# Second-FFN accumulator clearing: zero source, chunking and pacing on the sync queue

A Trainium2 kernel in raw Bass, reviewed for correctness before it was run.

## The reference

~~~python
import numpy as np
import jax
import jax.numpy as jnp
def _softmax(x, axis=-1):
    return jax.nn.softmax(x, axis=axis)
def _gelu(x):
    return jax.nn.gelu(x, approximate=True)
def _silu(x):
    return jax.nn.silu(x)
def _sigmoid(x):
    return jax.nn.sigmoid(x)
def _layernorm(x, axis=-1, eps=1e-05):
    m = jnp.mean(x, axis=axis, keepdims=True)
    v = jnp.var(x, axis=axis, keepdims=True)
    return (x - m) / jnp.sqrt(v + eps)
def _scatter_add(tgt, idx, src, axis=0):
    return tgt.at[idx].add(src)
def _segment_sum(src, seg, n):
    return jax.ops.segment_sum(src, seg, n)
kernel_name = 'mk_macaron_d1_jaxref_r8_3c3bdf'
def setup_inputs(seed: int=0):
    np.random.seed(seed)
    _w = jnp.asarray
    def _L0_attn_setup():
        import jax, jax.numpy as jnp
        import numpy as np
        EMBED_DIM = 256
        NUM_HEADS = 32
        NUM_KV_HEADS = 8
        HEAD_DIM = EMBED_DIM // NUM_HEADS
        KV_REPEAT = NUM_HEADS // NUM_KV_HEADS
        ROPE_BASE = 10000.0
        def rotate_half(x):
            x_even = x[..., ::2]
            x_odd = x[..., 1::2]
            return jnp.stack((-x_odd, x_even), axis=-1).reshape(x.shape)
        def rope_cos_sin(seq_len, dtype, start_pos=0):
            inv_freq = 1.0 / ROPE_BASE ** (jnp.arange(0, HEAD_DIM, 2, dtype=jnp.float32) / HEAD_DIM)
            pos = jnp.arange(start_pos, start_pos + seq_len, dtype=jnp.float32)
            freqs = jnp.outer(pos, inv_freq)
            cos = jnp.repeat(jnp.cos(freqs), 2, axis=-1).astype(dtype)
            sin = jnp.repeat(jnp.sin(freqs), 2, axis=-1).astype(dtype)
            return (cos[None, None], sin[None, None])
        key = jax.random.key(seed)
        ks = jax.random.split(key, 5)
        s = 0.02
        x = jax.random.normal(ks[0], (2, 256, EMBED_DIM), dtype=jnp.float32)
        Wq = jax.random.normal(ks[1], (EMBED_DIM, EMBED_DIM), dtype=jnp.float32) * s
        Wk = jax.random.normal(ks[2], (EMBED_DIM, NUM_KV_HEADS * HEAD_DIM), dtype=jnp.float32) * s
        Wv = jax.random.normal(ks[3], (EMBED_DIM, NUM_KV_HEADS * HEAD_DIM), dtype=jnp.float32) * s
        Wo = jax.random.normal(ks[4], (EMBED_DIM, EMBED_DIM), dtype=jnp.float32) * s
        return {'x': x, 'Wq': Wq, 'bq': jnp.zeros((EMBED_DIM,), jnp.float32), 'Wk': Wk, 'bk': jnp.zeros((NUM_KV_HEADS * HEAD_DIM,), jnp.float32), 'Wv': Wv, 'bv': jnp.zeros((NUM_KV_HEADS * HEAD_DIM,), jnp.float32), 'Wo': Wo, 'bo': jnp.zeros((EMBED_DIM,), jnp.float32)}
    _L0_attn_in = _L0_attn_setup()
    def _L0_ffn_setup():
        import jax, jax.numpy as jnp
        import numpy as np
        TOP_K = 4
        def _silu_and_mul(gu):
            g, u = jnp.split(gu, 2, axis=-1)
            return jax.nn.silu(g) * u
        key = jax.random.key(seed)
        ks = jax.random.split(key, 7)
        H, E, I, Is = (256, 16, 176, 704)
        s = 0.02
        return {'hidden_states': jax.random.normal(ks[0], (4, 128, H), dtype=jnp.float32), 'gate_w': jax.random.normal(ks[1], (E, H), dtype=jnp.float32) * s, 'sgate_w': jax.random.normal(ks[2], (1, H), dtype=jnp.float32) * s, 'w13': jax.random.normal(ks[3], (E, 2 * I, H), dtype=jnp.float32) * s, 'w2': jax.random.normal(ks[4], (E, H, I), dtype=jnp.float32) * s, 'shared_gate_up_w': jax.random.normal(ks[5], (2 * Is, H), dtype=jnp.float32) * s, 'shared_down_w': jax.random.normal(ks[6], (H, Is), dtype=jnp.float32) * s}
    _L0_ffn_in = _L0_ffn_setup()
    _d = {'L0_attn_x': _L0_attn_in['x'], 'L0_attn_Wq': _L0_attn_in['Wq'], 'L0_attn_bq': _L0_attn_in['bq'], 'L0_attn_Wk': _L0_attn_in['Wk'], 'L0_attn_bk': _L0_attn_in['bk'], 'L0_attn_Wv': _L0_attn_in['Wv'], 'L0_attn_bv': _L0_attn_in['bv'], 'L0_attn_Wo': _L0_attn_in['Wo'], 'L0_attn_bo': _L0_attn_in['bo'], 'L0_ffn_gate_w': _L0_ffn_in['gate_w'], 'L0_ffn_sgate_w': _L0_ffn_in['sgate_w'], 'L0_ffn_w13': _L0_ffn_in['w13'], 'L0_ffn_w2': _L0_ffn_in['w2'], 'L0_ffn_shared_gate_up_w': _L0_ffn_in['shared_gate_up_w'], 'L0_ffn_shared_down_w': _L0_ffn_in['shared_down_w']}
    _x0 = _d['L0_attn_x']
    _d['L0_attn_x'] = jax.random.normal(jax.random.fold_in(jax.random.key(seed), 1), (1, 1024, 256), dtype=_x0.dtype)
    del _x0
    return _d
def reference(L0_attn_x, L0_attn_Wq, L0_attn_bq, L0_attn_Wk, L0_attn_bk, L0_attn_Wv, L0_attn_bv, L0_attn_Wo, L0_attn_bo, L0_ffn_gate_w, L0_ffn_sgate_w, L0_ffn_w13, L0_ffn_w2, L0_ffn_shared_gate_up_w, L0_ffn_shared_down_w):
    def _L0_attn_ref(x, Wq, bq, Wk, bk, Wv, bv, Wo, bo):
        import jax, jax.numpy as jnp
        import numpy as np
        EMBED_DIM = 256
        NUM_HEADS = 32
        NUM_KV_HEADS = 8
        HEAD_DIM = EMBED_DIM // NUM_HEADS
        KV_REPEAT = NUM_HEADS // NUM_KV_HEADS
        ROPE_BASE = 10000.0
        def rotate_half(x):
            x_even = x[..., ::2]
            x_odd = x[..., 1::2]
            return jnp.stack((-x_odd, x_even), axis=-1).reshape(x.shape)
        def rope_cos_sin(seq_len, dtype, start_pos=0):
            inv_freq = 1.0 / ROPE_BASE ** (jnp.arange(0, HEAD_DIM, 2, dtype=jnp.float32) / HEAD_DIM)
            pos = jnp.arange(start_pos, start_pos + seq_len, dtype=jnp.float32)
            freqs = jnp.outer(pos, inv_freq)
            cos = jnp.repeat(jnp.cos(freqs), 2, axis=-1).astype(dtype)
            sin = jnp.repeat(jnp.sin(freqs), 2, axis=-1).astype(dtype)
            return (cos[None, None], sin[None, None])
        B, T, C = x.shape
        q = (x @ Wq + bq).reshape(B, T, NUM_HEADS, HEAD_DIM).transpose(0, 2, 1, 3)
        k = (x @ Wk + bk).reshape(B, T, NUM_KV_HEADS, HEAD_DIM).transpose(0, 2, 1, 3)
        v = (x @ Wv + bv).reshape(B, T, NUM_KV_HEADS, HEAD_DIM).transpose(0, 2, 1, 3)
        cos, sin = rope_cos_sin(T, q.dtype, start_pos=0)
        q = q * cos + rotate_half(q) * sin
        k = k * cos + rotate_half(k) * sin
        k_rep = jnp.repeat(k, KV_REPEAT, axis=1)
        v_rep = jnp.repeat(v, KV_REPEAT, axis=1)
        scale = np.sqrt(HEAD_DIM).astype(np.float32)
        scores = jnp.einsum('bhqd,bhkd->bhqk', q, k_rep) / scale
        qpos = jnp.arange(T)[:, None]
        kpos = jnp.arange(T)[None, :]
        scores = jnp.where((kpos > qpos)[None, None], -jnp.inf, scores)
        attn = jax.nn.softmax(scores, axis=-1)
        out = jnp.einsum('bhqk,bhkd->bhqd', attn, v_rep)
        out = out.transpose(0, 2, 1, 3).reshape(B, T, C)
        return out @ Wo + bo
    def _L0_ffn_ref(hidden_states, gate_w, sgate_w, w13, w2, shared_gate_up_w, shared_down_w):
        import jax, jax.numpy as jnp
        import numpy as np
        TOP_K = 4
        def _silu_and_mul(gu):
            g, u = jnp.split(gu, 2, axis=-1)
            return jax.nn.silu(g) * u
        B, S, H = hidden_states.shape
        x = hidden_states.reshape(-1, H)
        E = gate_w.shape[0]
        shared = _silu_and_mul(x @ shared_gate_up_w.T) @ shared_down_w.T
        shared = shared * jax.nn.sigmoid(x @ sgate_w.T)
        router_logits = x @ gate_w.T
        routing_weights = jax.nn.softmax(router_logits.astype(jnp.float32), axis=-1)
        topk_w, topk_ids = jax.lax.top_k(routing_weights, TOP_K)
        def body(acc, ew):
            w13_e, w2_e, e = ew
            coef = jnp.sum(jnp.where(topk_ids == e, topk_w, 0.0), axis=-1)
            h = _silu_and_mul(x @ w13_e.T)
            acc = acc + (h @ w2_e.T).astype(jnp.float32) * coef[:, None]
            return (acc, None)
        init = jnp.zeros((x.shape[0], H), dtype=jnp.float32)
        sparse_out, _ = jax.lax.scan(body, init, (w13, w2, jnp.arange(E)))
        out = shared + sparse_out.astype(x.dtype)
        return out.reshape(B, S, H)
    x = L0_attn_x
    x = x + 0.5 * _L0_ffn_ref(_layernorm(x, axis=-1), L0_ffn_gate_w, L0_ffn_sgate_w, L0_ffn_w13, L0_ffn_w2, L0_ffn_shared_gate_up_w, L0_ffn_shared_down_w)
    x = x + _L0_attn_ref(_layernorm(x, axis=-1), L0_attn_Wq, L0_attn_bq, L0_attn_Wk, L0_attn_bk, L0_attn_Wv, L0_attn_bv, L0_attn_Wo, L0_attn_bo)
    x = x + 0.5 * _L0_ffn_ref(_layernorm(x, axis=-1), L0_ffn_gate_w, L0_ffn_sgate_w, L0_ffn_w13, L0_ffn_w2, L0_ffn_shared_gate_up_w, L0_ffn_shared_down_w)
    return x
_drawn_inputs = setup_inputs
def setup_inputs(seed=0):
    import zlib
    import numpy as np
    out = dict(_drawn_inputs(seed))
    spreads = {'L0_attn_bq': (0.0, 0.8),
     'L0_attn_bk': (0.0, 0.8),
     'L0_attn_bv': (0.0, 0.281),
     'L0_attn_bo': (0.0, 0.1)}
    factors = {'L0_attn_Wq': 8.0,
     'L0_attn_Wk': 8.0,
     'L0_attn_Wv': 5.797,
     'L0_ffn_gate_w': 8.0,
     'L0_ffn_sgate_w': 8.0,
     'L0_ffn_w13': 8.0,
     'L0_ffn_w2': 8.0,
     'L0_ffn_shared_gate_up_w': 4.028,
     'L0_ffn_shared_down_w': 4.031}
    for name, (base, spread) in spreads.items():
        noise = np.random.default_rng([zlib.crc32(name.encode()), seed]).standard_normal(out[name].shape)
        drawn = base * np.exp(spread * noise) if base else spread * noise
        out[name] = jnp.asarray(drawn.astype(out[name].dtype))
    for name, factor in factors.items():
        out[name] = (out[name] * factor).astype(out[name].dtype)
    return out
~~~

## The kernel before

This version passed the check below.

Parts that the change does not touch are left out, as marked.

~~~python
import concourse.bass as bass
from concourse import mybir
from contextlib import ExitStack
F32, F16, BF16, I32 = mybir.dt.float32, mybir.dt.float16, mybir.dt.bfloat16, mybir.dt.int32
ALU, ACT, AX = mybir.AluOpType, mybir.ActivationFunctionType, mybir.AxisListType
P = 128
T, D = 1024, 256
TT = T // P
KC = D // P
NE, FE, FS = 16, 176, 704
TOPK = 4
FEXP = NE * FE
MX = FEXP // P
MT = -(-(FEXP + FS) // P)
FR = FEXP + FS - (MT - 1) * P
assert 2 * FR == P
NS = MT - MX
NX = T * 4 // P + NE - 1
FB = FE - P
WGU = 2 * KC * FE
WE_N = 2 * WGU + 4 * D
OFF_A, OFF_B = 2 * WGU, 2 * WGU + 2 * D
NST = 4
CAP = T + P
XR = D + NE + 16
PACK = 6
NG_E = 4
WC = 3 * D
NG = NE + 1
NC = 2
CH = T // NC
TPC = TT // NC
NP = TT // 2
NH, NKV, HD = 32, 8, 8
GQ = NH // NKV
QW, KW = NH * HD, NKV * HD
QKV = QW + 2 * KW
ROW = 32
GLO = P // ROW
GHI = NKV // GLO
EPS = 1e-5
WS = 64.0
NEG = -1.0e30
SCALE = HD ** -0.5
RING = 3
NA = 3
ORDER = (0, 1, 3, 4, 7, 6, 5, 2)
PLAN = ("111b1c0001b1c000000d0b13b000d00c0130b300d0000300300b30000b30220b000d0020300030d0300030300030022c0030"
# ... lines 49 to 61 left out
UH = NH // GHI
NROT = 4
LN_TILES = (TPC, 2)
LOW_POOL = (0, 1, 2, 3, 4, 5)
OUT_DVE = (3, 6)
LN_BASE = (0, 2, 6)
RINGED = ("pj", "kx", "q1", "m", "q2", "f1", "f2b", "f3")
# ... lines 69 to 75 left out
def attention_schedule():
    PE, DVE, ACTE, POOL = range(4)
# ... lines 78 to 94 left out
    for i, t in enumerate(ORDER):
        for g in range(GHI):
            for kt in range(t + 1):
                streams[3].append(("st", n, 2 * i + g, g, kt, i))
                streams[3] += [("ex", n, pair, 2 * i + g, g, kt, i) for pair in range(2)]
                if last:
                    streams[3].append(("pv",) + last)
# ... lines 102 to 113 left out
    runs_on = {"pj": (PE, DVE), "sp": (ACTE, DVE), "kx": (PE, ACTE), "q1": (PE, ACTE), "m": (PE, DVE),
               "q2": (PE, ACTE), "st": (PE,), "ex": (ACTE,), "pv": (PE,), "o": (ACTE,), "f1": (PE, DVE),
               "f2a": (ACTE, POOL), "f2b": (PE, ACTE), "f3": (PE, DVE), "va": (DVE,), "sd": (ACTE, DVE),
               "nm": (DVE,), "lg": (PE,)}
    def engines(e):
        if e[0] == "mx":
            return (DVE, POOL) if ORDER[e[1] // 2] >= 4 else (POOL,)
        if e[0] == "hl":
            return (ACTE, POOL) if e[1] in LOW_POOL else (ACTE, DVE)
        if e[0] == "tr":
            return (PE, DVE) if e[1] in OUT_DVE else (PE, ACTE)
        return runs_on[e[0]]
    order = []
# ... lines 127 to 136 left out
def expert_spans(m):
    f, out = m * P, []
    while f < (m + 1) * P:
        e, i = divmod(f, FE)
        n = min(FE - i, (m + 1) * P - f)
        out.append((e, i, f - m * P, n))
        f += n
    return out
def build(nc, x_in, w_in, gate_in, qkvo_in, bias_in, rope_in, ident_in, mask_in, out):
    ctx = ExitStack()
    with ctx:
        def sb(name, shape, dt):
            return ctx.enter_context(nc.sbuf_tensor(name, shape, dt))
        def sem(name):
            return ctx.enter_context(nc.semaphore(name))
        psum = ctx.enter_context(nc.psum_tensor("psum", [P, 8 * 512], F32))
        bank = [psum[:, 512 * i:512 * (i + 1)] for i in range(8)]
        xg_dram = nc.dram_tensor("xg_dram", (NE * CAP + P, XR), F32).ap()
        acc_dram = [[nc.dram_tensor(f"acc_dram{f}{a}", (T + P, D), F32).ap() for a in range(NA)] for f in range(2)]
# ... lines 156 to 203 left out
        vals = sb("vals", [P, TT, NKV, 32], F32)
        early = vals[:, :, :, :].rearrange("p t g n -> p (t g n)")[:, 0:(TOPK - 1) * XR]
        early_f = early.rearrange("p (i n) -> p i n", n=XR)
        early_i = early.bitcast(I32).rearrange("p (i n) -> p i n", n=XR)
        early_h = early.bitcast(F16).rearrange("p (i n) -> p i n", n=2 * XR)
        pad_sb = sb("pad_sb", [P, XR], F32)
        pad_f = pad_sb[:, :]
        rot_a = sb("rot_a", [P, NROT, QW + KW], F32)
        maskf = rot_a[:, 0, 0:P]
# ... lines 213 to 218 left out
        begun = qTs[:, 2 * (NX + 1) * NE:4 * (NX + 1) * NE].bitcast(F32).rearrange("p (i e) -> p i e", e=NE)
        zeros = rot_b[:, 0:D]
        m_part = sb("m_part", [P, NH, 2], F32)
        oT = sb("oT", [P, 2, 512], F32)
        whose = oT[:, :, :].rearrange("p a n -> p (a n)")[:, 0:(NX + 1) * NE].rearrange("p (i e) -> p i e", e=NE)
        tab_f = oT[0:1, 1, 256:496].rearrange("p (a n) -> p a n", a=5)
        o_rs = sb("o_rs", [P, 2, GQ, GLO], F32)
        o_tok = sb("o_tok", [P, D], F32)
        slot = o_tok[:, 0:32].bitcast(I32).rearrange("p (t k) -> p t k", t=TT)
        tab_e = o_tok[0:1, 32:32 + (NX + 1) // PACK].bitcast(I32)
        tab_r = o_tok[0:1, 80:128].bitcast(I32)
        tab_p = o_tok[0:1, 128:144].bitcast(I32)
        o_hl = sb("o_hl", [P, 2, D], F16)
        oTT = sb("oTT", [P, 2, KC, P], F16)
        st = sb("st", [P, TT, 6], F32)
        mv = sb("mv", [P, TT, 2], F32)
        sd = sb("sd", [P, TT], F32)
        rs = sb("rs", [P, TT], F32)
        lg = sb("lg", [P, TT, NG], F32)
        mx = sb("mx", [P, TT], F32)
        ex = sb("ex", [P, TT, NG], F32)
        zeros2 = ex[:, :, :].rearrange("p t n -> p (t n)")[:, 0:P]
        den = sb("den", [P, TT, 2], F32)
        rden = sb("rden", [P, TT, 2], F32)
        pr = sb("pr", [P, TT, NE + TOPK], F32)
        top = sb("top", [P, TT, 8], F32)
        rest = sb("rest", [P, TT, NE + TOPK], F32)
        coef = sb("coef", [P, 4], F32)
        add_to = sb("add_to", [P, 8], I32)
        coef_of = sb("coef_of", [P, NE], F32)
        ones = sb("ones", [P, P], F16)
        below = sb("below", [P, P], F16)
        e_row = sb("e_row", [P, NE], F32)
        step128 = sb("step128", [P, TT], F32)
        index = sb("index", [P, NX + 1], F32)
        place = sb("place", [P, PACK], F32)
        s_x = [sem(f"s_x{t}") for t in range(TT)]
        s_const = sem("s_const")
        s_late = sem("s_late")
        s_w = [sem(f"s_w{i}") for i in range(NST)]
        s_dve = sem("s_dve")
        s_pool = sem("s_pool")
        s_iota = sem("s_iota")
# ... lines 262 to 282 left out
        s_tab_p = sem("s_tab_p")
        s_zero = [sem(f"s_zero{f}") for f in range(2)]
        s_token = sem("s_token")
        s_coef = sem("s_coef")
        s_scat = [sem(f"s_scat{i}") for i in range(TOPK)]
        s_pad = sem("s_pad")
        s_laid = sem("s_laid")
        s_gu = [sem(f"s_gu{c}") for c in range(NC)]
        s_sg = [sem(f"s_sg{c}") for c in range(NC)]
        s_v = [sem(f"s_v{c}") for c in range(NC)]
        s_hhi = [sem(f"s_hhi{c}") for c in range(NC)]
        s_hlo = [sem(f"s_hlo{c}") for c in range(NC)]
        s_y = [sem(f"s_y{c}") for c in range(NC)]
        s_shared = sem("s_shared")
        s_xg = [sem(f"s_xg{i}") for i in range(8)]
        s_xgp = sem("s_xgp")
        s_xgT = sem("s_xgT")
        s_gue = sem("s_gue")
        s_sge = sem("s_sge")
        s_he = sem("s_he")
        s_hhie = sem("s_hhie")
        s_hloe = sem("s_hloe")
        s_hp = sem("s_hp")
        s_hTe = sem("s_hTe")
        s_ye = sem("s_ye")
        s_ysb = sem("s_ysb")
        s_add = [sem(f"s_add{i}") for i in range(NA)]
        s_acc_first = [sem(f"s_acc_first{g}") for g in range(NP)]
        s_acc_next = [sem(f"s_acc_next{g}") for g in range(NP)]
        s_acc = [sem(f"s_acc{g}") for g in range(NP)]
        s_zero_src = sem("s_zero_src")
        s_w_zero = sem("s_w_zero")
        s_hagain = sem("s_hagain")
        s_comb = sem("s_comb")
        s_ident = sem("s_ident")
        s_out = sem("s_out")
        s_ready = sem("s_ready")
        s_swap = sem("s_swap")
        s_rot = sem("s_rot")
        s_qkhi = sem("s_qkhi")
        s_qklo = sem("s_qklo")
        s_fill = [sem(f"s_fill{i}") for i in range(RING)]
        s_free = [sem(f"s_free{i}") for i in range(RING)]
        s_m = sem("s_m")
        s_whole = sem("s_whole")
        s_mhi = sem("s_mhi")
        s_st = sem("s_st")
        s_exp = sem("s_exp")
        s_pv = sem("s_pv")
        s_oT = sem("s_oT")
        s_ohi = sem("s_ohi")
        s_olo = sem("s_olo")
        N_CONST, N_LATE = 2 * 16, (2 + GLO) * 16
# ... lines 336 to 350 left out
        def lows_up_to(p):
            own = p in LOW_POOL
            return s_xl[0 if own else 1], 2 * TPC + sum((q in LOW_POOL) == own for q in range(p + 1))
        def transposed_out(eng, p):
            if p in OUT_DVE:
                eng.wait_ge(s_xTd, sum(q in OUT_DVE for q in range(p + 1)))
            else:
                eng.wait_ge(s_xT, 2 * TT + sum(q not in OUT_DVE for q in range(p + 1)))
        def free_of(e):
            return s_free[turn[e] % RING]
        def tile_rows(n, kind):
            s = n % NX
            rows, first = {F32: (row_f, early_f), F16: (row_h, early_h), I32: (row_i, early_i)}[kind]
            return first[:, s, :] if s < TOPK - 1 else rows[:, n % 8, :]
        def adds_up_to(n):
            return 16 * (n // NA + 1)
        def loads_up_to(j):
            return j // NST + 1
        def job_parts(j, part):
# ... lines 370 to 377 left out
            if kind == "P":
                out = []
                for half in range(2):
                    tile = src[:, half * 2 * D:(half + 1) * 2 * D].rearrange("p (u k n) -> p k u n", u=2, k=KC)
                    for e, f, c, n in expert_spans(i + half):
                        to = W_ex[:, e, part * WGU:(part + 1) * WGU].rearrange("p (k u f) -> p k u f", k=KC, u=2)
                        out += [(to[:, k, :, f:f + n], tile[:, k, :, c:c + n]) for k in range(KC)]
                return out
            off = OFF_A if kind == "A" else OFF_B
            at = [(0, P)] if kind == "A" else [(64, FB)] if part else [(0, 64), (64, FB)]
            return [(W_ex[r:r + rows, NG_E * i:NG_E * (i + 1), off + part * D:off + (part + 1) * D],
                     src[0:rows].rearrange("p (e n) -> p e n", e=NG_E)) for r, rows in at]
# ... lines 390 to 397 left out
        def load_job(eng, j):
# ... lines 399 to 406 left out
            elif kind == "P":
                eng.dma_start(to.rearrange("p (m n) -> p m n", m=2),
                              w_in[i:i + 2, :, 0:2 * D].rearrange("m p n -> p m n")).then_inc(done, 16)
            else:
                rows = w_rows[NG_E * i * FE:NG_E * (i + 1) * FE, :].rearrange("(e f) n -> f e n", e=NG_E)
                to = to.rearrange("p (e n) -> p e n", e=NG_E)
                if kind == "A":
                    eng.dma_start(to, rows[0:P]).then_inc(done, 16)
                else:
                    eng.dma_start(to[0:FB], rows[P:FE]).then_inc(done, 16)
        @block.sync
        def _(sp):
            def load_tokens(f, s):
                n = f * NX + s
                if s == 0:
                    sp.wait_ge(s_tab, f + 1)
                    sp.wait_ge(s_pad, 16 * (NE + 1))
                if s < TOPK:
                    sp.wait_ge(s_scat[TOPK - 1 - s], 16 * TT * (f + 1))
                if n >= 8:
                    sp.wait_ge(s_xgp, n - 7)
                    sp.wait_ge(s_coef, n - 7)
                r = sp.value_load(tab_r[0:1, s:s + 1], min_val=0, max_val=NE * CAP)
                sp.dma_start(tile_rows(n, F32), xg_dram[bass.ds(r, P), :]).then_inc(s_xg[n % 8], 16)
            def fill_pads():
                sp.wait_ge(s_pad_src, 1)
                sp.dma_start(xg_dram[NE * CAP:NE * CAP + P, :], pad_f).then_inc(s_pad, 16)
                sp.wait_ge(s_tab_p, 1)
                for e in range(NE):
                    r = sp.value_load(tab_p[0:1, e:e + 1], min_val=0, max_val=NE * CAP - P)
                    sp.dma_start(xg_dram[bass.ds(r, P), :], pad_f).then_inc(s_pad, 16)
            def lay_pads(e):
                sp.dma_start(xg_dram[e * CAP:(e + 1) * CAP, :].rearrange("(j p) d -> p j d", p=P),
                             pad_f.unsqueeze(1).to_broadcast([P, CAP // P, XR])).then_inc(s_laid, 16)
            def clear_first(a):
                sp.dma_start(acc_dram[0][a].rearrange("(t p) d -> p t d", p=P),
                             zeros.unsqueeze(1).to_broadcast([P, TT + 1, D])).then_inc(s_zero[0], 16)
            def clear_second(i):
                a, half = i // 2, slice(i % 2 * P, (i % 2 + 1) * P)
                sp.dma_start(acc_dram[1][a][:, half].rearrange("(t p) d -> p t d", p=P),
                             zeros2.unsqueeze(1).to_broadcast([P, TT + 1, P])).then_inc(s_zero[1], 16)
            def load_sums(f):
                last = f * NX + NX - 1
                sp.wait_ge(s_ye, last + 1)
                for i, n in enumerate((last - 2, last - 1, last)):
                    sp.wait_ge(s_add[n % NA], adds_up_to(n))
                    done = (s_acc_first, s_acc_next, s_acc)[i]
                    for g in range(NP):
                        rows = acc_dram[f][n % NA][g * 2 * P:(g + 1) * 2 * P, :].rearrange("(t p) d -> p t d", p=P)
                        sp.dma_start(acc[(2, 0, 1)[i]][:, 2 * g:2 * g + 2, :], rows).then_inc(done[g], 16)
            xv = x_in.rearrange("(t p) d -> t p d", p=P)
            for t in range(TT):
                sp.dma_start(x_res[:, t, :], xv[t]).then_inc(s_x[t], 16)
                if t == TPC - 1:
                    sp.dma_start(ident[:], ident_in).then_inc(s_const, 16)
                    sp.dma_start(gate_f[:], gate_in).then_inc(s_const, 16)
                if t >= TT - 2:
                    load_job(sp, t - TT + 2)
            for j in range(2, NST):
                load_job(sp, j)
            sp.dma_start(maskf, mask_in[:, 0, :]).then_inc(s_late, 16)
            for gl in range(GLO):
                sp.dma_start(mask_rows_f[ROW * gl:ROW * (gl + 1)],
                             mask_in[:, 0, :].rearrange("(b q) n -> q b n", q=ROW)).then_inc(s_late, 16)
            sp.dma_start(rope[:], rope_in).then_inc(s_late, 16)
            fill_pads()
            ov = out.rearrange("(t p) d -> p t d", p=P)
            for f in range(2):
                if f:
                    sp.wait_ge(s_zero_src, 1)
                    for e in range(NE):
                        sp.wait_ge(s_m, max(e, 1))
                        if e < 2 * NA:
                            clear_second(e)
                        lay_pads(e)
                for s in range(NX):
                    load_tokens(f, s)
                    if f == 0 and 3 <= s < 3 + NA:
                        clear_first(s - 3)
                load_sums(f)
            for g in range(NP):
                pair = slice(2 * g, 2 * g + 2)
                sp.wait_ge(s_comb, NP + g + 1)
                sp.dma_start(ov[:, pair, :], x_res[:, pair, :]).then_inc(s_out, 16)
            sp.wait_ge(s_out, 16 * NP)
        @block.gpsimd
        def _(pool):
            def constants():
                nc.gpsimd.iota(e_row[:], pattern=[[CAP, NE]], base=1, channel_multiplier=0,
                               allow_small_or_imprecise_dtypes=True)
                nc.gpsimd.iota(step128[:], pattern=[[P, TT]], base=0, channel_multiplier=0,
                               allow_small_or_imprecise_dtypes=True)
                nc.gpsimd.iota(index[:], pattern=[[1, NX + 1]], base=0, channel_multiplier=0,
                               allow_small_or_imprecise_dtypes=True)
                for j in range(PACK):
                    nc.gpsimd.memset(place[:, j:j + 1], float(NE ** j))
                nc.gpsimd.memset(ones[:], 1.0)
                nc.gpsimd.memset(zeros, 0.0).then_inc(s_pool, 1)
                pool.wait_ge(s_pool, 1)
                nc.gpsimd.affine_select(out=below[:], in_=ones[:], pattern=[[1, P]], compare_op=ALU.is_gt, fill=0.0,
                                        base=0, channel_multiplier=-1).then_inc(s_iota, 1)
            def attention_tiles(s):
                if s == 18:
                    pool.wait_ge(s_wlo, len(jobs))
                    nc.gpsimd.memset(kT[:, 0:NKV // 2, :].rearrange("p g n -> p (g n)").bitcast(F32), 0.0)
                elif s == 24:
                    nc.gpsimd.memset(kT[:, NKV // 2:NKV, :].rearrange("p g n -> p (g n)").bitcast(F32), 0.0)
                elif s == 28:
                    nc.gpsimd.memset(kaug[:], 0.0)
                    nc.gpsimd.memset(vals[:], 0.0).then_inc(s_pool, 1)
                elif s == 30:
                    nc.gpsimd.memset(zeros2, 0.0).then_inc(s_zero_src, 1)
                elif s == 32:
                    pool.wait_ge(s_pool, 2)
                    nc.gpsimd.memset(kaug[:, :, :, 24:26], -1.0)
                    nc.gpsimd.memset(vals[:, :, :, HD:HD + 1], 1.0).then_inc(s_ready, 1)
            def pad_rows():
                nc.gpsimd.memset(pad_f[:, 0:D + NE], 0.0)
                nc.gpsimd.iota(pad_f[:, D + NE:XR].bitcast(I32), pattern=[[0, XR - D - NE]], base=T,
                               channel_multiplier=1).then_inc(s_pad_src, 1)
            def token_numbers():
                nc.gpsimd.iota(token, pattern=[[P, TT], [0, XR - D - NE]], base=0,
                               channel_multiplier=1).then_inc(s_token, 1)
            def low_parts(r):
                for t in range(TPC):
                    if r == 1 and t == 2:
                        pool.wait_ge(s_comb, NP)
                        nc.gpsimd.memset(qaug[:, :, :, 24:32], 0.0).then_inc(s_ready, 1)
                    pool.wait_ge(s_xh, r * TT + t + 1)
                    nc.gpsimd.tensor_tensor(x_hl[:, t, 1, :], xn[:, t, :], x_hl[:, t, 0, :],
                                            ALU.subtract).then_inc(s_xl[0], 1)
            def scatter(f):
                pool.wait_ge(s_token, f + 1)
                pool.wait_ge(s_slot, f + 1)
                for h in range(2):
                    pool.wait_ge(s_xl[h], low_done[h] if f else TPC)
                if f:
                    pool.wait_ge(s_laid, 16 * NE)
                for k in reversed(range(TOPK)):
                    for t in range(TT):
                        nc.gpsimd.indirect_dma_start(
                            xg_dram, bass.IndirectOffsetOnAxis(ap=slot[:, t, k:k + 1], axis=0),
                            row_f[:, t, :], None).then_inc(s_scat[k], 16)
            def add_up(f, s):
                n = f * NX + s
                pool.wait_ge(s_ysb, n + 1)
                if s == 0:
                    pool.wait_ge(s_zero[f], 32 * NA if f else 16 * NA)
                if n >= NA:
                    pool.wait_ge(s_add[n % NA], adds_up_to(n - NA))
                nc.gpsimd.indirect_dma_start(
                    acc_dram[f][n % NA], bass.IndirectOffsetOnAxis(ap=add_to[:, n % 8:n % 8 + 1], axis=0),
                    y_sb[:, n % 4, :], None, compute_op=ALU.add).then_inc(s_add[n % NA], 16)
            constants()
            token_numbers()
            pad_rows()
            nc.gpsimd.memset(W_ex[:, :, OFF_B + D:WE_N].bitcast(F32), 0.0).then_inc(s_w_zero, 1)
            low_parts(0)
            scatter(0)
            for s in range(NX):
                add_up(0, s)
                attention_tiles(s)
            low_parts(1)
            wholes = highs = 0
            for kind, p in pool_events:
                if kind == "mx":
                    u, t, h = p, ORDER[p // 2], slice(UH * (p % 2), UH * (p % 2 + 1))
                    m_all = m_part[:, h, 0]
                    if t >= 4:
                        wholes += 1
                        pool.wait_ge(s_whole, wholes)
                    else:
                        taken(pool, last_m[u])
                    nc.gpsimd.tensor_copy(qaug[:, t, h, 24], m_all).then_inc(s_mhi, 1)
                    highs += 1
                    pool.wait_ge(s_mhi, highs)
                    nc.gpsimd.tensor_tensor(qaug[:, t, h, 25], m_all, qaug[:, t, h, 24], ALU.subtract).then_inc(s_m, 1)
                elif kind == "f2a":
                    pool.wait_ge(s_ohi, p + 1)
                    nc.gpsimd.tensor_tensor(o_hl[:, 1], o_tok[:], o_hl[:, 0], ALU.subtract).then_inc(s_olo, 1)
                else:
                    pool.wait_ge(s_xh, 2 * TT + p + 1)
                    nc.gpsimd.tensor_tensor(x_hl[:, ORDER[p], 1, :], xn[:, ORDER[p], :], x_hl[:, ORDER[p], 0, :],
                                            ALU.subtract).then_inc(s_xl[0], 1)
            token_numbers()
# ... lines 592 to 595 left out
        def _(act):
# ... lines 597 to 605 left out
            def layer_norm(r):
                def deviation(g):
                    act.wait_ge(s_var, LN_BASE[r] + g + 1)
                    part = slice(g * LN_TILES[r], (g + 1) * LN_TILES[r])
                    nc.scalar.activation(sd[:, part], mv[:, part, 1], ACT.Sqrt).then_inc(s_sd, 1)
                def high_part(t):
# ... lines 612 to 634 left out
            def silu(f, s, c):
                n, rows = f * NS + s, FR if s == NS - 1 else P
                act.wait_ge(s_gu[c], n + 1)
                if n >= 1:
# ... lines 639 to 641 left out
            def high(f, s, c):
                n, rows = f * NS + s, FR if s == NS - 1 else P
                act.wait_ge(s_v[c], n + 1)
                if n >= 2:
                    act.wait_ge(s_y[c], n - 1)
                nc.scalar.activation(hT[0:rows, 0, s % 2, c * CH:(c + 1) * CH], v[0:rows, s % 2, c, :],
                                     ACT.Copy).then_inc(s_hhi[c], 1)
            def tokens_out(n):
                act.wait_ge(s_xgp, n + 1)
                if n >= 2:
                    act.wait_ge(s_gue, n - 1)
                nc.scalar.activation(xgT[:, n % 2, :], x_bank[n % 2][:, 0:256].bitcast(F16),
                                     ACT.Copy).then_inc(s_xgT, 1)
            def silu_expert(n):
                act.wait_ge(s_gue, n + 1)
                if n >= 2:
                    act.wait_ge(s_he, n - 1)
                nc.scalar.activation(sg_e[:, n % 2, :], gu_bank[n % 2][:, 0:FE], ACT.Silu,
                                     scale=1.0 / WS).then_inc(s_sge, 1)
            def high_expert(n):
                act.wait_ge(s_he, n + 1)
                if n >= 2:
                    act.wait_ge(s_hp, n - 1)
                nc.scalar.activation(h_hi[:, n % 2], h_e[:, n % 2, :], ACT.Copy).then_inc(s_hhie, 1)
                nc.scalar.activation(h_again[:, n % 2], h_e[:, n % 2, P:FE], ACT.Copy).then_inc(s_hagain, 1)
            def ffn(f):
                act.wait_ge(s_d, f + 1)
                if f:
                    act.wait_ge(s_zero[1], 32 * NA)
                nc.scalar.activation(ex[:], lg[:], ACT.Exp).then_inc(s_ex, 1)
                for s in range(NS):
                    for c in range(NC):
                        silu(f, s, c)
                        if f == 0:
                            for j in jobs_of_position(s, c):
                                weights_high(j)
                        high(f, s, c)
                for s in range(-1, NX + 2):
                    n = f * NX + s
                    if s + 1 < NX:
                        tokens_out(n + 1)
                    if 0 <= s < NX:
                        silu_expert(n)
                    if 0 <= s < NX:
                        high_expert(n)
                    if f == 0 and s in job_of_tile:
                        weights_high(job_of_tile[s])
            layer_norm(0)
            ffn(0)
            layer_norm(1)
            for e in act_events:
                kind, t = e[0], e[1]
                if kind == "sp":
                    act.wait_ge(s_rot, t + 1)
                    if t == 0:
                        act.wait_ge(s_ready, 2)
                    q = rot_a[:, t % NROT, 0:QW].rearrange("p (h d) -> p h d", d=HD).unsqueeze(2)
                    k = rot_a[:, t % NROT, QW:QW + KW].rearrange("p (h d) -> p h d", d=HD).unsqueeze(2)
                    nc.scalar.activation(qaug[:, t].rearrange("p h (a d) -> p h a d", d=HD)[:, :, 0:4:2, :],
                                         q.to_broadcast([P, NH, 2, HD]), ACT.Copy)
                    nc.scalar.activation(kaug[:, t].rearrange("p h (a d) -> p h a d", d=HD)[:, :, 0:2, :],
                                         k.to_broadcast([P, NKV, 2, HD]), ACT.Copy).then_inc(s_qkhi, 1)
                elif kind == "kx":
                    ps = filled(act, e)[:, 0:P].bitcast(F16).rearrange("p (a n) -> p a n", a=GHI)
                    for g in range(GLO):
                        rows = slice(ROW * g, ROW * (g + 1))
                        ins = nc.scalar.activation(kT[rows, g:NKV:GLO, t * P:(t + 1) * P], ps[rows], ACT.Copy)
                    ins.then_inc(free_of(e), 1)
                elif kind == "sd":
                    act.wait_ge(s_var, LN_BASE[2] + t + 1)
                    part = slice(0, TT) if t == 0 else slice(ORDER[-1], ORDER[-1] + 1)
                    nc.scalar.activation(sd[:, part], mv[:, part, 1], ACT.Sqrt).then_inc(s_sd, 1)
                elif kind == "hl":
# ... lines 715 to 724 left out
                elif kind == "q2":
                    ps = filled(act, e)[:, 0:GQ * P // 2].bitcast(F16)
                    nc.scalar.activation(qT2[:, t % 4].rearrange("p a n -> p (a n)"), ps,
                                         ACT.Copy).then_inc(free_of(e), 1)
                elif kind == "ex":
                    n, pair = e[1], e[2]
                    act.wait_ge(s_st, 2 * n + pair + 1)
# ... lines 732 to 752 left out
        def _(dve):
# ... lines 754 to 758 left out
            def layer_norm(r):
                size = LN_TILES[r]
                def statistics(g):
                    tiles = range(g * size, (g + 1) * size)
                    for t in tiles:
                        if r == 0:
                            dve.wait_ge(s_x[t], 16)
                        else:
                            dve.wait_ge(s_comb, g + 1)
                        ins = nc.vector.bn_stats(st[:, t, :], x_res[:, t, :])
# ... lines 769 to 774 left out
                def normalise(t):
                    if t % size == 0:
                        g = t // size
                        dve.wait_ge(s_sd, LN_BASE[r] + g + 1)
                        part = slice(t, t + size)
                        link(nc.vector.reciprocal(rs[:, part], sd[:, part]))
                    nc.vector.tensor_scalar(xn[:, t, :], x_res[:, t, :], mv[:, t, 0:1], rs[:, t:t + 1],
# ... lines 782 to 813 left out
            def router(f):
# ... lines 815 to 818 left out
                nc.vector.tensor_tensor(lg[:, :, 0:NE], lg[:, :, 0:NE],
                                        mx[:, :].unsqueeze(2).to_broadcast([P, TT, NE]), ALU.subtract)
                nc.vector.tensor_scalar(lg[:, :, NE:NG], lg[:, :, NE:NG], -1.0, None, ALU.mult).then_inc(s_d, 1)
                nc.vector.memset(sel[:, TT, :], 0.0)
                dve.wait_ge(s_ex, f + 1)
                nc.vector.tensor_reduce(den[:, :, 0:1], ex[:, :, 0:NE], axis=AX.X, op=ALU.add)
                link(nc.vector.tensor_scalar(den[:, :, 1:2], ex[:, :, NE:NG], 1.0, None, ALU.add))
                link(nc.vector.reciprocal(rden[:], den[:]))
                link(nc.vector.tensor_tensor(pr[:, :, 0:NE], ex[:, :, 0:NE],
                                             rden[:, :, 0:1].to_broadcast([P, TT, NE]), ALU.mult))
                for t in range(TT):
                    ins = nc.vector.max(top[:, t, :], pr[:, t, :])
                link(ins)
                link(nc.vector.memset(top[:, :, TOPK:8], -1.0))
                for t in range(TT):
                    ins = nc.vector.match_replace(out=rest[:, t, :], in_to_replace=top[:, t, :],
# ... lines 835 to 842 left out
            def chosen(keys, offset):
                at = rank[:, 0:TT * NE].rearrange("p (t e) -> p t e", t=TT)
                link(nc.vector.tensor_tensor(keys, at, offset.unsqueeze(1).to_broadcast([P, TT, NE]), ALU.add))
                link(nc.vector.scalar_tensor_tensor(out=keys, in0=rest[:, :, 0:NE], scalar=0.0, in1=keys,
                                                    op0=ALU.is_lt, op1=ALU.mult))
            def slots(f):
# ... lines 849 to 857 left out
                link(ins)
                nc.vector.tensor_scalar(slot[:], key8[:, :, 0:TOPK], -1.0, None, ALU.add).then_inc(s_slot, 1)
            def tables(f, piece):
                count, nx = rank[:, TT * NE:(TT + 1) * NE], NX + 1
                numbers = index[:].unsqueeze(2).to_broadcast([P, nx, NE])
                if piece == 1:
                    link(nc.vector.tensor_scalar(tab_f[:, 3, 0:NE], e_row[0:1], -1.0, None, ALU.add))
                    if f == 0:
                        nc.vector.tensor_tensor(tab_p, tab_f[:, 3, 0:NE], count[0:1], ALU.add).then_inc(s_tab_p, 1)
                    link(nc.vector.tensor_tensor(over, count.unsqueeze(2).to_broadcast([P, NE, TT]),
                                                 step128[:].unsqueeze(1).to_broadcast([P, NE, TT]), ALU.is_gt))
                    link(nc.vector.tensor_reduce(tiles_e, over, axis=AX.X, op=ALU.add))
                    link(nc.vector.tensor_scalar(tiles_e, tiles_e, 1.0, None, ALU.max))
                    link(nc.vector.tensor_tensor_scan(ends, ones[:, 0:NE], tiles_e, 0.0, ALU.mult, ALU.add))
                    link(nc.vector.tensor_tensor(starts, ends, tiles_e, ALU.subtract))
                elif piece == 2:
                    nc.vector.tensor_tensor(past, numbers, ends.unsqueeze(1).to_broadcast([P, nx, NE]), ALU.is_ge)
                    link(nc.vector.tensor_tensor(begun, numbers, starts.unsqueeze(1).to_broadcast([P, nx, NE]),
                                                 ALU.is_ge))
                elif piece == 3:
                    link(nc.vector.tensor_tensor(whose, begun, past, ALU.subtract))
                    nc.vector.tensor_reduce(tab_f[:, 4, 0:nx], past[0:1], axis=AX.X, op=ALU.add)
                    link(nc.vector.tensor_tensor(begun[0:1], past[0:1],
                                                 tiles_e[0:1].unsqueeze(1).to_broadcast([1, nx, NE]), ALU.mult))
                else:
                    nc.vector.tensor_reduce(tab_f[:, 1, 0:nx], begun[0:1], axis=AX.X, op=ALU.add)
                    link(nc.vector.tensor_scalar(tab_f[:, 0, 0:nx], tab_f[:, 4, 0:nx], NE - 1.0, None, ALU.min))
                    numbers = tab_f[:, 0, 0:nx].rearrange("p (i j) -> p i j", j=PACK)
                    link(nc.vector.tensor_tensor(numbers, numbers, place[0:1].unsqueeze(1)
                                                 .to_broadcast([1, nx // PACK, PACK]), ALU.mult))
                    link(nc.vector.tensor_reduce(tab_f[:, 3, 0:nx // PACK], numbers, axis=AX.X, op=ALU.add))
# ... lines 889 to 937 left out
            def coefficient(f, s):
                n = f * NX + s
                dve.wait_ge(s_xg[n % 8], 16 * (n // 8 + 1))
                if n >= 8:
                    dve.wait_ge(s_add[(n - 8) % NA], adds_up_to(n - 8))
                nc.vector.tensor_copy(add_to[:, n % 8:n % 8 + 1], tile_rows(n, I32)[:, D + NE:D + NE + 1])
                nc.vector.scalar_tensor_tensor(out=coef_of[:], in0=tile_rows(n, F32)[:, D:D + NE], scalar=1.0,
                                               in1=whose[:, s, :], op0=ALU.mult, op1=ALU.mult,
                                               accum_out=coef[:, n % 4:n % 4 + 1]).then_inc(s_coef, 1)
            def result_out(n):
                dve.wait_ge(s_ye, n + 1)
                dve.wait_ge(s_coef, n + 1)
                if n >= 4:
                    dve.wait_ge(s_add[(n - 4) % NA], adds_up_to(n - 4))
                nc.vector.tensor_scalar(y_sb[:, n % 4, :], y_bank[n % 2][:, 0:D], coef[:, n % 4:n % 4 + 1], None,
                                        ALU.mult).then_inc(s_ysb, 1)
# ... lines 954 to 1414 left out
def program_and_arrays(np, bacc, x, Wq, bq, Wk, bk, Wv, bv, Wo, bo, gate_w, sgate_w, w13, w2, sgu, sdn):
# ... lines 1416 to 1436 left out
    sign = np.tile(np.array([-1.0, 1.0], f32), HD // 2)
# ... lines 1438 to 1445 left out
    aps = [nc.dram_tensor(k, a.shape, F32, kind="ExternalInput").ap() for k, a in arrays.items()]
    out = nc.dram_tensor("out_dram", (T, D), F32, kind="ExternalOutput").ap()
# ... lines 1448 to 1450 left out
~~~

## The change

The three DRAM accumulators of the second FFN are now cleared from the all-zero part of `pad_f`, so the separate `zeros2` view of `ex`, its Pool memset and ScalarE's wait before the second softmax all go away. Clearing is cut into nine DMAs of three 128-row blocks each. They are issued after the pad rows are laid and paced by the progress of the second token scatter, so that the clears interleave with the scatter DMAs instead of delaying the pads. The first accumulate of the second FFN waits for all nine.

~~~diff
--- before.py
+++ after.py
@@ -236,9 +236,8 @@
         rs = sb("rs", [P, TT], F32)
         lg = sb("lg", [P, TT, NG], F32)
         mx = sb("mx", [P, TT], F32)
         ex = sb("ex", [P, TT, NG], F32)
-        zeros2 = ex[:, :, :].rearrange("p t n -> p (t n)")[:, 0:P]
         den = sb("den", [P, TT, 2], F32)
         rden = sb("rden", [P, TT, 2], F32)
         pr = sb("pr", [P, TT, NE + TOPK], F32)
         top = sb("top", [P, TT, 8], F32)
@@ -309,9 +308,8 @@
         s_add = [sem(f"s_add{i}") for i in range(NA)]
         s_acc_first = [sem(f"s_acc_first{g}") for g in range(NP)]
         s_acc_next = [sem(f"s_acc_next{g}") for g in range(NP)]
         s_acc = [sem(f"s_acc{g}") for g in range(NP)]
-        s_zero_src = sem("s_zero_src")
         s_w_zero = sem("s_w_zero")
         s_hagain = sem("s_hagain")
         s_comb = sem("s_comb")
         s_ident = sem("s_ident")
@@ -441,11 +439,12 @@
             def clear_first(a):
                 sp.dma_start(acc_dram[0][a].rearrange("(t p) d -> p t d", p=P),
                              zeros.unsqueeze(1).to_broadcast([P, TT + 1, D])).then_inc(s_zero[0], 16)
             def clear_second(i):
-                a, half = i // 2, slice(i % 2 * P, (i % 2 + 1) * P)
-                sp.dma_start(acc_dram[1][a][:, half].rearrange("(t p) d -> p t d", p=P),
-                             zeros2.unsqueeze(1).to_broadcast([P, TT + 1, P])).then_inc(s_zero[1], 16)
+                a, c = divmod(i, 3)
+                sp.wait_ge(s_scat[TOPK - 1 - (6 + 2 * i) // TT], 16 * (TT + (6 + 2 * i) % TT))
+                sp.dma_start(acc_dram[1][a].rearrange("(c t p) d -> c p t d", c=3, p=P)[c],
+                             pad_f[:, 0:D].unsqueeze(1).to_broadcast([P, (TT + 1) // 3, D])).then_inc(s_zero[1], 16)
             def load_sums(f):
                 last = f * NX + NX - 1
                 sp.wait_ge(s_ye, last + 1)
                 for i, n in enumerate((last - 2, last - 1, last)):
@@ -472,14 +471,13 @@
             fill_pads()
             ov = out.rearrange("(t p) d -> p t d", p=P)
             for f in range(2):
                 if f:
-                    sp.wait_ge(s_zero_src, 1)
                     for e in range(NE):
                         sp.wait_ge(s_m, max(e, 1))
-                        if e < 2 * NA:
-                            clear_second(e)
                         lay_pads(e)
+                    for i in range(3 * NA):
+                        clear_second(i)
                 for s in range(NX):
                     load_tokens(f, s)
                     if f == 0 and 3 <= s < 3 + NA:
                         clear_first(s - 3)
@@ -513,10 +511,8 @@
                     nc.gpsimd.memset(kT[:, NKV // 2:NKV, :].rearrange("p g n -> p (g n)").bitcast(F32), 0.0)
                 elif s == 28:
                     nc.gpsimd.memset(kaug[:], 0.0)
                     nc.gpsimd.memset(vals[:], 0.0).then_inc(s_pool, 1)
-                elif s == 30:
-                    nc.gpsimd.memset(zeros2, 0.0).then_inc(s_zero_src, 1)
                 elif s == 32:
                     pool.wait_ge(s_pool, 2)
                     nc.gpsimd.memset(kaug[:, :, :, 24:26], -1.0)
                     nc.gpsimd.memset(vals[:, :, :, HD:HD + 1], 1.0).then_inc(s_ready, 1)
@@ -550,9 +546,9 @@
             def add_up(f, s):
                 n = f * NX + s
                 pool.wait_ge(s_ysb, n + 1)
                 if s == 0:
-                    pool.wait_ge(s_zero[f], 32 * NA if f else 16 * NA)
+                    pool.wait_ge(s_zero[f], 48 * NA if f else 16 * NA)
                 if n >= NA:
                     pool.wait_ge(s_add[n % NA], adds_up_to(n - NA))
                 nc.gpsimd.indirect_dma_start(
                     acc_dram[f][n % NA], bass.IndirectOffsetOnAxis(ap=add_to[:, n % 8:n % 8 + 1], axis=0),
@@ -665,10 +661,8 @@
                 nc.scalar.activation(h_hi[:, n % 2], h_e[:, n % 2, :], ACT.Copy).then_inc(s_hhie, 1)
                 nc.scalar.activation(h_again[:, n % 2], h_e[:, n % 2, P:FE], ACT.Copy).then_inc(s_hagain, 1)
             def ffn(f):
                 act.wait_ge(s_d, f + 1)
-                if f:
-                    act.wait_ge(s_zero[1], 32 * NA)
                 nc.scalar.activation(ex[:], lg[:], ACT.Exp).then_inc(s_ex, 1)
                 for s in range(NS):
                     for c in range(NC):
                         silu(f, s, c)
~~~

## The check

The check is the build for the chip, then a run in the instruction-level simulator with its race detector on. The run must end, and the outputs must be finite and agree with the reference within bounds. The ways it can end:

A. it passes
B. a data race: two accesses to the same memory (SBUF, PSUM or DRAM) that nothing orders, a PSUM bank conflict among them
C. a semaphore race: a wait that different increments can meet, or an increment or clear that is not ordered with a wait and can change what the wait sees
D. deadlock or hang: instructions wait on each other for ever, whether the build finds the cycle, the simulator stops, or the run times out
E. NaN or inf turns up in an output or on the way
F. wrong values: finite, but they differ from the reference by more than the check allows
G. a read of memory that was never written or still holds another tile's data, or an access out of bounds
H. the build refuses the kernel: no space, an operand or instruction that the hardware rules do not allow, or a check of the builder such as low-precision accumulation
I. the chip stops the program with an error

## The review, before the run

**Zero source.** `pad_rows` writes `pad_f[:, 0:D + NE]` to 0.0 once and signals `s_pad_src`, which SP has already waited for in `fill_pads`. `pad_sb` is its own tensor, and `lay_pads` reads it at the same stage in the version that passed. The slice `pad_f[:, 0:D]` excludes the integer columns. Safe.

**Shapes and cover.** `acc_dram[1][a]` has T + P = 1152 rows. With `c=3, p=P`, t is 3, so `[c]` gives [128, 3, 256], and the source broadcasts to [P, 9 // 3, D]. `divmod(i, 3)` over i = 0..8 reaches every (a, c) pair once. Safe.

**Count of `s_zero[1]`.** Nine DMAs of 16 make 144, and `add_up(1, 0)` waits for `48 * NA` = 144. This wait is for the full total, so it identifies all nine clears. Later adds follow it in Pool order. `load_sums(1)` follows the adds through `s_add`. Safe.

**Removed orderings.**
- With `zeros2` gone, no DMA reads `ex`, so ScalarE needs no wait before the second Exp. `s_d` still orders it with the DVE.
- SP's wait on `s_zero_src` is covered by `sp.wait_ge(s_m, max(e, 1))`. Pool raises `s_m` only after every `add_up(0, s)`, so all first-round reads of `xg_dram` are over before `lay_pads`.
- No visible line still uses `zeros2` or `s_zero_src`.

**Deadlock.** SP issues all sixteen `lay_pads` before the first new wait. `scatter(1)` needs `s_laid` = 256, `s_slot`, `s_token` and `s_xl`, none of which depends on the clears. Keeping the old ScalarE wait on `s_zero[1]` would have closed a cycle through Exp, slots and scatter, but it is removed. The largest new wait is 224 and each `s_scat` ends at 256, so every wait can be met.

**The new pacing waits.** These deserve the least trust:
`sp.wait_ge(s_scat[TOPK - 1 - (6 + 2 * i) // TT], 16 * (TT + (6 + 2 * i) % TT))`.
After the first FFN each `s_scat[k]` stands at 128. In `scatter(1)` Pool issues eight indirect DMAs per k, each with `.then_inc(s_scat[k], 16)`, and has no wait between them. The nine waits are:
- i = 0: `s_scat[3]` ≥ 224
- i = 1: `s_scat[2]` ≥ 128
- i = 2, 3, 4: `s_scat[2]` ≥ 160, 192, 224
- i = 5: `s_scat[1]` ≥ 128
- i = 6, 7, 8: `s_scat[1]` ≥ 160, 192, 224

The two waits for 128 were already met in the first round. The other seven stop part-way through a group of eight DMAs that may all be in flight. For i = 0, 96 new increments are wanted out of 128 possible. They need not come from t = 0..5, since t = 6 and t = 7 can supply some.

The Trainium skill's page "DMA: Bandwidth & Descriptors" says that a DMA's 16 increments come separately from engines that finish independently. It adds that DMAs sharing a semaphore in flight can fill one another's count. Being on one Pool queue does not order their completions.

Every other visible DMA wait avoids this, for example:
- `s_x[t]` and, within one FFN, `done[g]` give each DMA its own semaphore.
- `s_pad`, `s_laid`, `s_zero` and the old `s_scat` waits ask for the full total.
- `s_add` has at most one DMA outstanding per semaphore.

For data the ambiguity is harmless, because a clear reads `pad_f` and writes `acc_dram[1]`, and neither depends on the scatter. It is still a wait that different increments can meet, which a detector that checks semaphores reports whatever the purpose of the wait. The run would pass only if the detector treats completions on the Pool queue as ordered.

**Numerics.** Nothing changes. The accumulators start from the same zeros.

Chances: A 20%, B 4%, C 69%, D 3%, E 0.5%, F 1%, G 1%, H 1%, I 0.5%.

Forecast: C

## The result

The version failed with a semaphore race.

~~~text
SemaphoreRace: SP (I-1093) waits for semaphore $147 s_scat3 >= 224, which can be met by Pool (I-2371) (incremented it to 144), Pool (I-2374) (incremented it to 160), Pool (I-2377) (incremented it to 176), Pool (I-2380) (incremented it to 192), Pool (I-2383) (incremented it to 208), Pool (I-2386) (incremented it to 224) and also by Pool (I-2377) (incremented it to 176), Pool (I-2380) (incremented it to 192), Pool (I-2383) (incremented it to 208), Pool (I-2386) (incremented it to 224), Pool (I-2389) (incremented it to 240), Pool (I-2392) (incremented it to 256): on hardware the wait may pass after either.
~~~

## The repair

A later version passed the same check. Against the failing version:

~~~diff
--- before.py
+++ after.py
@@ -435,19 +435,19 @@
                     sp.dma_start(xg_dram[bass.ds(r, P), :], pad_f).then_inc(s_pad, 16)
             def lay_pads(e):
                 sp.dma_start(xg_dram[e * CAP:(e + 1) * CAP, :].rearrange("(j p) d -> p j d", p=P),
                              pad_f.unsqueeze(1).to_broadcast([P, CAP // P, XR])).then_inc(s_laid, 16)
             def clear_first(a):
                 sp.dma_start(acc_dram[0][a].rearrange("(t p) d -> p t d", p=P),
                              zeros.unsqueeze(1).to_broadcast([P, TT + 1, D])).then_inc(s_zero[0], 16)
             def clear_second(i):
                 a, c = divmod(i, 3)
-                sp.wait_ge(s_scat[TOPK - 1 - (6 + 2 * i) // TT], 16 * (TT + (6 + 2 * i) % TT))
+                sp.wait_ge(s_scat[TOPK - 1 - a], 32 * TT)
                 sp.dma_start(acc_dram[1][a].rearrange("(c t p) d -> c p t d", c=3, p=P)[c],
                              pad_f[:, 0:D].unsqueeze(1).to_broadcast([P, (TT + 1) // 3, D])).then_inc(s_zero[1], 16)
             def load_sums(f):
                 last = f * NX + NX - 1
                 sp.wait_ge(s_ye, last + 1)
                 for i, n in enumerate((last - 2, last - 1, last)):
                     sp.wait_ge(s_add[n % NA], adds_up_to(n))
                     done = (s_acc_first, s_acc_next, s_acc)[i]
                     for g in range(NP):
~~~

## Why

The fault is the pacing wait added to `clear_second`:
`sp.wait_ge(s_scat[TOPK - 1 - (6 + 2 * i) // TT], 16 * (TT + (6 + 2 * i) % TT))`.

For i = 0, with TT = 8 and TOPK = 4, the index is 3 - 6 // 8 = 3 and the value is 16 * (8 + 6) = 224. That is the tool's wait, `s_scat3 >= 224`.

The first scatter leaves `s_scat[3]` at 8 * 16 = 128. SP has already waited for that value in `load_tokens(0, 0)`, through `16 * TT * (f + 1)`. In `scatter(1)` Pool then issues eight indirect DMAs for k = 3, one per t, each with `.then_inc(s_scat[k], 16)`. No wait stands between them, so all eight can be in flight together. In issue order they would raise the count to 144, 160, 176, 192, 208, 224, 240 and 256.

Reaching 224 from 128 takes 96, which is as much as six of the eight DMAs add. Issue order does not fix which six complete first. The message prints two such sets. One runs from the increment to 144 through the one to 224, the DMAs of t = 0 to 5. The other runs from the increment to 176 through the one to 256, the DMAs of t = 2 to 7. Both add up to 96, so the wait does not identify what has finished.

By the same arithmetic six more waits stop inside a group: i = 2, 3, 4 on `s_scat[2]` and i = 6, 7, 8 on `s_scat[1]`, each at 160, 192 and 224. The waits of i = 1 and i = 5 ask for 128, which the first round had already met, so they paced nothing. The tool printed only the first case. Whether it would report the other six is not run.

The repair is one line: `sp.wait_ge(s_scat[TOPK - 1 - a], 32 * TT)`. Here 32 * 8 = 256 is the total of both scatters, 16 DMAs of 16 on each semaphore. No proper subset of those 16 DMAs can reach 256, and no later DMA in the code shown increments these semaphores, so only one set of increments meets the wait. With a = 0, 1, 2 the three clears of each accumulator wait for the whole group of k = 3, 2 or 1.

This cures the semaphore fault rather than hiding it, because the threshold now names a definite event. It adds no cycle: `load_tokens(1, s)` already waits for the same 256 on these semaphores, and `scatter(1)` waits for nothing that the clears signal.

The repair gives up finer pacing. Three clears are now released per finished group, instead of being spread over its DMAs. What that costs in time is not shown.

The rest of the change stays as it was and has no part in the fault. This covers the zeros taken from `pad_f[:, 0:D]`, the split into nine DMAs, the total `48 * NA` in `add_up`, and the removal of `zeros2`, `s_zero_src` and ScalarE's wait.

Dropping the pacing wait would also remove the ambiguous condition, and no visible data depends on it. That is not run.

## On a chip

The wait could pass on a chip after different sets of scatter DMAs, since the Trainium skill's page "DMA: Bandwidth & Descriptors" says that DMAs in flight on one semaphore can fill one another's count. By the code shown this would shift only when the clears start: they read `pad_f` and write `acc_dram[1]`, the scatter touches neither, and both the first accumulate and the token loads wait for full totals. No harm to the values is therefore visible, though no chip run is shown.

## The review in hindsight

The review was right. The deciding step was to turn the formula into nine index and value pairs and compare each with the 128 left by the first scatter and the eight unordered DMAs that follow. That gave "i = 0: `s_scat[3]` ≥ 224" and "They need not come from t = 0..5, since t = 6 and t = 7 can supply some", which is the content of the tool's message.

It also kept apart two questions that are easy to merge: whether the clear's data depends on the scatter, which it does not, and whether the wait identifies its increments, which it does not either. Its remaining 20% for a pass rested on whether the detector takes completions on the Pool queue as ordered. The run shows that it did not do so for these DMAs.

## What to carry to other kernels

When a wait is added to pace one stream by another's progress, compare its value with the number of DMAs that can be in flight on that semaphore. A value part-way through an unordered group can be met by several subsets, even when all the DMAs come from one queue. Check that every DMA that can be in flight on that semaphore is either counted in full by the wait or issued only after the counted ones have been waited for, or that each in-flight DMA has its own semaphore. Here the checker objected although the wait guarded no visible data.
